# Three graph-attention layers with residual adds and normalization over an edge list

A Trainium2 kernel in raw Bass, and a series of changes to it. Each change is traced through the code, then its result is given.

The kernel alternates a node phase and an edge phase for three layers, and every engine runs its own queue, ordered against the others only by hand-written semaphores. In a node phase `tiles` walks tiles of 128 nodes in two alternating buffers: SP loads rows, PE transposes and multiplies by the weights, ACT copies results out of PSUM, DVE combines and normalizes, and Pool stores the rows of `tab[l]`. In an edge phase Pool gathers sixteen table rows blocks per group into one half of `G`, the halves alternating by `b`, while PE, ACT and DVE form attention weights and add per-item sums into `acc`. `seg_done` counts finished items, and Pool waits on it before it refills a half of `G`. `carry_wait` is a one-column Pool add into `pool_pad` that stands behind a wait so that a Pool instruction takes that wait.

## The inputs

The reference program's inputs, by name, type and shape:

~~~text
x: float32 [6250, 256]
src: int32 [100000]
dst: int32 [100000]
L0_gnn_Wl1: float32 [256, 256]
L0_gnn_Wr1: float32 [256, 256]
L0_gnn_att1: float32 [4, 64]
L0_gnn_b1: float32 [256]
L0_gnn_Wl2: float32 [256, 256]
L0_gnn_Wr2: float32 [256, 256]
L0_gnn_att2: float32 [4, 64]
L0_gnn_b2: float32 [256]
L1_gnn_W: float32 [8, 256, 32]
L1_gnn_a: float32 [8, 64]
~~~

## The kernel

This version passes the check below. Parts that the changes do not touch are left out, as marked.

~~~python
from contextlib import ExitStack
import concourse.bass as bass
from concourse import mybir
P = 128
GI = 16
D = 256
ROW = D + 8
BIG = 1e30
SLOPE = 0.2
EPS = 1e-5
ALU = mybir.AluOpType
ACT = mybir.ActivationFunctionType
AX = mybir.AxisListType
F32 = mybir.dt.float32
BF16 = mybir.dt.bfloat16
I32 = mybir.dt.int32
DVE = mybir.EngineType.DVE
PE = mybir.EngineType.PE
def sizes(n_nodes, n_edges):
    tiles = -(-n_nodes // P)
    chunks = n_edges // P + 1
    while (chunks + tiles - 1) % (2 * GI):
        chunks += 1
    return tiles, chunks, chunks + tiles - 1
def cut(n):
    blocks = next(b for b in range(1, n + 1) if n % b == 0 and n // b <= P)
    return blocks, n // blocks
def gnn_program(nc, x, src, dst, wl1, wr1, att1, b1, wl2, wr2, att2, b2, w_gat, a_gat, out):
    N = out.shape[0]
    CHUNKS = dst.shape[0]
    TILES = x.shape[0] // P
    ITEMS = CHUNKS + TILES - 1
    NG = ITEMS // GI
    NB, BS = cut(ITEMS)
    CB, CS = cut(CHUNKS)
    assert NG % 2 == 0 and NG >= 4 and N % P and TILES >= 4
    FB = 4
    LAST = N - (TILES - 1) * P
    tab = [nc.dram_tensor(f"table{l}", (TILES * P, ROW), F32, kind="Internal").ap() for l in range(3)]
    hx_dram = nc.dram_tensor("hx_dram", (TILES * P, D), F32, kind="Internal").ap()
    rel_dram = nc.dram_tensor("rel_dram", (ITEMS, P), BF16, kind="Internal").ap()
    key_dram = nc.dram_tensor("key_dram", (ITEMS * P + 2,), F32, kind="Internal").ap()
    flag_dram = nc.dram_tensor("flag_dram", (ITEMS, 4 * P), F32, kind="Internal").ap()
    with ExitStack() as ctx:
        def sb(name, shape, dt=F32):
            return ctx.enter_context(nc.sbuf_tensor(name, shape, dt))
        def psum(name, shape):
            return ctx.enter_context(nc.psum_tensor(name, shape, F32))
        def sem(name):
            return ctx.enter_context(nc.semaphore(name))
# ... lines 51 to 54 left out
        G = sb("gathered", [P, 2, GI, ROW])
# ... lines 56 to 66 left out
        DT = sb("DT", [P, 2, GI * P], BF16)
        Dm = sb("Dm", [P, 4, P])
        Z = sb("Z", [P, 2, D])
# ... lines 70 to 88 left out
        def in_g(*shape):
            words = 1
            for n in shape:
                words *= n
            a = G[:].rearrange("p b i r -> p (b i r)")[:, g_at[0]:g_at[0] + words]
            g_at[0] += words
            return a if len(shape) == 1 else a.rearrange("p (a c) -> p a c", a=shape[0])
        W = in_g(2, 544)
        attb = in_g(2, D)
        bias = in_g(D)
        wtmp = in_g(D)
        hbuf = in_g(2, D)
        hT = in_g(2, D)
        r1 = in_g(ROW)
        zs = in_g(D)
        own = in_g(2, ROW)
        res = in_g(2, D)
        tmp = in_g(2, D)
        ex = in_g(2, D)
        pos = in_g(2, D)
        nd = in_g(4, 8 * TILES)
        xls = sb("xls", [P, 2, ROW])
        xr = sb("xr", [P, 2, ROW])
        small = sb("small", [P, 8, 8])
        pool_pad = sb("pool_pad", [P, 2])
        pX = psum("pX", [P, 2, 512])
        pZ = psum("pZ", [P, 2, 512])
        pS = psum("pS", [P, 2, 512])
        pL = psum("pL", [P, 512])
        pM = psum("pM", [P, 512])
        at = [0]
        def carve(words):
            a = acc_mem[:, at[0]:at[0] + words]
            at[0] += words
            assert at[0] <= acc_mem.shape[1]
            return a
        g_src = carve(NB * P).bitcast(I32)[0:BS].rearrange("p (b e) -> p b e", b=NB)
        g_dst = carve(NB * P).bitcast(I32)[0:BS].rearrange("p (b e) -> p b e", b=NB)
        dstf = carve(NB * P)[0:BS].rearrange("p (b e) -> p b e", b=NB)
        rel = carve(NB * P)[0:BS].rearrange("p (b e) -> p b e", b=NB)
# ... lines 129 to 134 left out
        KI = max(ITEMS, P)
# ... lines 136 to 206 left out
        def heads(l):
            return 8 if l == 2 else 4
        def flags_need(l, gh, b):
            H = heads(l)
            n = gh + 1 + (l * (NG // 2) if l < 2 else 0)
            return flags_in[l // 2][b], n * (16 * H)
        def landed_need(l, gh):
            return (gh + (l * (NG // 2) + 1)) * 16
        def groups(eng, l, body):
            body(0, 0, True, False)
            if l == 0:
                body(0, 1, True, True)
                body(1, 0, True, True)
            with eng.Fori(1 if l == 0 else 0, NG // 2 - 1) as j:
                body(j, 1, True, True)
                body(j + 1, 0, True, True)
            body(NG // 2 - 1, 1, True, True)
            body(NG // 2, 0, False, True)
        HALF = [(TILES + 1) // 2, TILES // 2]
        def tiles(eng, now, behind, last=None):
            def step(t, b, h, ahead=True, back=True):
                if now and ahead:
                    now(t, b, h)
                if behind and back:
                    behind(t - 1, 1 - b, h if b else h - 1)
                if last and ahead:
                    last(t, b, h)
            step(0, 0, 0, back=False)
            step(1, 1, 0)
            step(2, 0, 1)
            step(3, 1, 1)
            with eng.Fori(2, max(3, TILES // 2)) as j:
                step(j * 2, 0, j)
                step(j * 2 + 1, 1, j)
            if TILES % 2:
                step(TILES - 1, 0, TILES // 2)
            step(TILES, TILES % 2, TILES // 2, ahead=False)
        def static(v):
            return isinstance(v, int)
        def per_h(ap, H):
            return ap[:, 0:GI * H].rearrange("p (h i) -> p i h", h=H)
        SECOND = {7: (0, 1), 8: (2, 3), 9: (4, 5), 10: (6, 7), 11: (8, 9), 12: (10, 11), 13: (12, 13), 14: (14,), 15: (15,)}
        @block.sync
        def _(sp):
            with nc.allow_non_contiguous_dma(reason="one column of dst, once"):
                sp.dma_start(ki[0:CS, 0, 0:CB], dst[:, P - 1:P].rearrange("(j p) o -> p (j o)", p=CS)).then_inc(pre_ld, 16)
            def weights(l):
# ... lines 254 to 269 left out
                        sp.dma_start(bias, (b1, b2)[l - 1].partition_broadcast(P)).then_inc(w_in, 16)
            def attention_blocks(l):
                att = (att1, att2)[l]
                with nc.allow_non_contiguous_dma(reason="256 attention weights as columns"):
                    for h in range(4):
                        r, q = h % 2, h // 2
                        sp.dma_start(attblk[r * 64:(r + 1) * 64, q, h:h + 1],
                                     att[h:h + 1, :].rearrange("o c -> c o")).then_inc(att_in, 16)
            def rows(t):
                return bass.ds(t * P, P)
            def node_loads(l):
                def load(t, b, h):
                    if not (static(t) and t < 2):
                        if l == 0:
                            sp.wait_ge(h_turned, t - 1)
                        elif l == 1:
                            sp.wait_ge(acc_read, t - 1)
                        else:
                            sp.wait_ge(var_ready, t + ((l - 2) * TILES - 1))
                    if l == 0:
                        sp.dma_start(hbuf[:, b, :], x[rows(t), :]).then_inc(h_in[b], 16)
                    if l in (1, 2):
                        sp.dma_start(own[:, b, :], tab[l - 1][rows(t), :]).then_inc(own_in[b], 16)
                    if l in (2, 3):
                        sp.dma_start(res[:, b, :], (x if l == 2 else hx_dram)[rows(t), :]).then_inc(res_in[b], 16)
                tiles(sp, load, None)
            def group_loads(l):
                H = heads(l)
                def body(gh, b):
                    G1 = gh * 2 + (b + l * NG)
                    if not (static(G1) and G1 < 2):
                        sp.wait_ge(s_oh, G1 - 1)
                    k0 = (gh * 2 + b) * GI
                    sp.dma_start(DT[:, b, :], rel_dram[bass.ds(k0, GI), :].rearrange("k e -> (k e)").partition_broadcast(P)).then_inc(relb_in[b], 16)
                    if not (static(G1) and G1 < 2):
                        sp.wait_ge(s_m, G1 - 1)
                    for h in range(H):
                        sp.dma_start(flags[h * GI:(h + 1) * GI, b].rearrange("p f e -> p (f e)"),
                                     flag_dram[bass.ds(k0, GI), :]).then_inc(flags_in[l // 2][b], 16)
# ... lines 309 to 319 left out
            sp.dma_start(flat, key).then_inc(pre_key, 16)
            sp.dma_start(key_dram[0:1], zeros[0:1, 0:1]).then_inc(pre_key, 16)
            sp.dma_start(key_dram[1 + ITEMS * P:2 + ITEMS * P], zeros[0:1, 0:1]).then_inc(pre_key, 16)
            sp.wait_ge(pre_key, 48)
            sp.wait_ge(pre_act, 3)
# ... lines 325 to 343 left out
        def _(pool):
            nc.gpsimd.memset(ones[:], 1.0)
            nc.gpsimd.memset(ones_b[:], 1.0)
            nc.gpsimd.memset(zeros[:], 0.0)
            nc.gpsimd.memset(xls[:], 0.0)
            nc.gpsimd.memset(attblk[:], 0.0).then_inc(pre_ones, 1)
            nc.gpsimd.iota(iota_k_i, [[1, KI]], base=0, channel_multiplier=0)
            nc.gpsimd.iota(ki[:, 1, 0:CB], [[CS, CB]], base=0, channel_multiplier=1)
            nc.gpsimd.iota(ki[:, 2, 0:NB], [[BS, NB]], base=0, channel_multiplier=1).then_inc(pre_iota, 1)
            pool.wait_ge(pre_v, PV_COL)
            for b in range(NB):
                for to, frm in ((g_dst, dst), (g_src, src)):
                    nc.gpsimd.indirect_dma_start(
                        out=to[:, b, :], out_offset=None, in_=frm,
                        in_offset=bass.IndirectOffsetOnAxis(ap=ki[0:BS, 0, b:b + 1], axis=0)).then_inc(pre_gather, 16)
            def carry_wait(word=0):
                nc.gpsimd.tensor_tensor(pool_pad[:, word:word + 1], zeros[:, 0:1], zeros[:, 0:1], ALU.add)
            def node_pool(l):
                cols = slice(D, ROW) if l == 2 else slice(0, ROW)
                def clear(t, b, h):
                    if not (static(t) and t == 0 and l == 1):
                        pool.wait_ge(acc_zero, t + (l - 1) * TILES)
                    pool.wait_ge(acc_read, t + ((l - 1) * TILES + 1))
                    carry_wait(1)
                    nc.gpsimd.tensor_copy(acc[:, bass.ds(t, 1), :].rearrange("p o r -> p (o r)"), zeros[:]).then_inc(acc_zero, 1)
                def keep(t, b, h):
                    T = t + l * TILES
                    pool.wait_ge(xls_ready, T + 1)
                    pool.dma_start(tab[l][bass.ds(t * P, P), :], xls[:, b, :]).then_inc(stored[b], 16)
                    if l == 2:
                        pool.wait_ge(h_ready, t + (TILES + 1))
                        pool.dma_start(hx_dram[bass.ds(t * P, P), :], hbuf[:, b, :]).then_inc(hx_stored[b], 16)
                    if l < 2:
                        pool.wait_ge(self_ready, T + 1)
                    else:
                        pool.wait_ge(xr_ready, T + 1)
                    part = [x3[:, bass.ds(t, 1), s, cols].rearrange("p o r -> p (o r)") for s in range(3)]
                    nc.gpsimd.tensor_copy(part[0], xr[:, b, cols]).then_inc(split_step, 1)
                    pool.wait_ge(split_step, T * 3 + 1)
                    carry_wait()
                    nc.gpsimd.tensor_tensor(r1[:, cols], xr[:, b, cols], part[0], ALU.subtract).then_inc(split_step, 1)
                    pool.wait_ge(split_step, T * 3 + 2)
                    nc.gpsimd.tensor_copy(part[1], r1[:, cols]).then_inc(split_step, 1)
                    pool.wait_ge(split_step, T * 3 + 3)
                    carry_wait()
                    nc.gpsimd.tensor_tensor(part[2], r1[:, cols], part[1], ALU.subtract).then_inc(split_done, 1)
                tiles(pool, clear if l else None, keep)
                pool.wait_ge(mm_done, (l + 1) * TILES)
                pool.wait_ge(split_done, (l + 1) * TILES)
                if l > 0:
                    pool.wait_ge(h_ready, l * TILES)
                if l == 2:
                    for b in range(2):
                        pool.wait_ge(hx_stored[b], 16 * HALF[b])
                for b in range(2):
                    pool.wait_ge(stored[b], 16 * HALF[b] * (l + 1))
            def gathers(l):
                def body(gh, b, fresh):
                    G1 = gh * 2 + (b + l * NG)
                    k0 = (gh * 2 + b) * GI
                    if not fresh:
                        pool.wait_ge(seg_done, G1 * GI - GI)
                    nc.gpsimd.tensor_copy(idx[:, b, :], src_items[:, bass.ds(k0, GI)]).then_inc(idx_ready, 1)
                    pool.wait_ge(idx_ready, G1 + 1)
                    carry_wait()
                    for i in range(GI):
                        nc.gpsimd.indirect_dma_start(
                            out=G[:, b, i, :], out_offset=None, in_=tab[l],
                            in_offset=bass.IndirectOffsetOnAxis(ap=idx[:, b, i:i + 1], axis=0)).then_inc(landed[b][i], 16)
                body(0, 0, l == 0)
                body(0, 1, l == 0)
                with pool.Fori(1, NG // 2) as j:
                    body(j, 0, False)
                    body(j, 1, False)
            for l in range(3):
                node_pool(l)
                if l == 0:
                    pool.wait_ge(pre_v, PV_END)
                gathers(l)
            def store_out(t, b, h):
                pool.wait_ge(h_ready, t + (2 * TILES + 1))
                if static(t) and t == TILES - 1:
                    pool.dma_start(out[t * P:N, :], hbuf[0:LAST, b, :]).then_inc(out_stored[b], 16)
                else:
                    pool.dma_start(out[bass.ds(t * P, P), :], hbuf[:, b, :]).then_inc(out_stored[b], 16)
            tiles(pool, None, store_out)
            for b in range(2):
                pool.wait_ge(out_stored[b], 16 * HALF[b])
        @block.scalar
        def _(act):
            act.wait_ge(pre_pe, 2)
            for b in range(NB):
                ins = nc.scalar.activation(t_row[0:1, b * BS:(b + 1) * BS], pX[0:1, b // FB, (b % FB) * BS:(b % FB + 1) * BS], ACT.Copy)
            ins.then_inc(pre_act, 1)
            act.wait_ge(pre_pe, 3)
            for b in range(NB):
                ins = nc.scalar.activation(rel_items[:, b * BS:(b + 1) * BS], pZ[:, b // FB, (b % FB) * BS:(b % FB + 1) * BS], ACT.Copy)
            ins.then_inc(pre_act, 1)
            act.wait_ge(pre_pe, 4)
            for b in range(NB):
                ins = nc.scalar.activation(src_items[:, b * BS:(b + 1) * BS], pS[:, b // FB, (b % FB) * BS:(b % FB + 1) * BS], ACT.Copy)
            ins.then_inc(pre_act, 1)
            act.wait_ge(pre_pe, 5)
            for b in range(NB):
                at_b = slice((b % FB) * BS, (b % FB + 1) * BS)
                ins = nc.scalar.activation(last_items[:, b * BS:(b + 1) * BS], pS[:, b // FB, at_b], ACT.Copy)
            ins.then_inc(pre_act, 1)
            def node_act(l):
                def now(t, b, h):
                    T = t + l * TILES
                    if l == 1:
                        act.wait_ge(o_ready, t + 1)
                        if not (static(t) and t < 2):
                            act.wait_ge(h_ready, t - 1)
                        nc.scalar.activation(pos[:, b, :], tmp[:, b, :], ACT.Relu)
                        nc.scalar.activation(ex[:, b, :], tmp[:, b, :], ACT.Relu, scale=-1.0).then_inc(elu_neg, 1)
                        act.wait_ge(elu_neg, t + 1)
                        nc.scalar.activation(ex[:, b, :], ex[:, b, :], ACT.Exp, scale=-1.0).then_inc(elu_exp, 1)
                    if l >= 2:
                        act.wait_ge(var_ready, t + ((l - 2) * TILES + 1))
                        nc.scalar.activation(small[:, 4 * b + 3, 2:3], small[:, 4 * b + 3, 1:2], ACT.Sqrt).then_inc(std_ready, 1)
                def turned(t, b, h):
                    act.wait_ge(h_turned, t + (l * TILES + 1))
                    if not (l == 0 and static(t) and t < 2):
                        act.wait_ge(mm_done, t + (l * TILES - 1))
                    nc.scalar.activation(hT[:, b, :], pZ[:, b, 0:D], ACT.Copy).then_inc(ht_ready, 1)
                def products(t, b, h):
                    T = t + l * TILES
                    act.wait_ge(mm_done, T + 1)
                    if not (l == 0 and static(t) and t < 2):
                        act.wait_ge(stored[b], (h + l * HALF[b]) * 16)
                        act.wait_ge(split_done, T - 1)
                    width = ROW if l == 2 else D + 4
                    nc.scalar.activation(xls[:, b, 0:width], pX[:, b, 0:width], ACT.Copy).then_inc(xls_ready, 1)
                    if l < 2:
                        nc.scalar.activation(xr[:, b, 0:D + 4], pS[:, b, 0:D + 4], ACT.Copy).then_inc(xr_ready, 1)
                    else:
                        nc.scalar.activation(xr[:, b, D:ROW], pX[:, b, ROW:ROW + 8], ACT.Copy).then_inc(xr_ready, 1)
                if l == 0:
                    tiles(act, turned, products)
                elif l == 1:
                    tiles(act, now, products, turned)
                elif l == 2:
                    tiles(act, now, lambda t, b, h: (turned(t, b, h), products(t, b, h)))
                else:
                    tiles(act, now, None)
            def edge_act(l):
                H = heads(l)
                def body(gh, b, first, second):
                    G1 = gh * 2 + (b + l * NG)
                    Gq = G1 - 1
                    q0 = (gh * 2 + b) * GI - GI
                    c = 1 - b
                    def relu(i):
                        act.wait_ge(zt_done, G1 * GI + (i + 1))
                        if not (static(G1) and G1 == 0 and i < 2):
                            act.wait_ge(log_done, G1 * GI + (i - 1))
                        nc.scalar.activation(reluT[:, i % 2, :], pZ[:, i % 2, 0:D], ACT.Relu).then_inc(relu_done, 1)
                    for i in range(GI):
                        if first and l < 2:
                            act.wait_ge(z_done, G1 * GI + (i + 1))
                            nc.scalar.activation(exs[:, b, i, :], pX[:, i % 2, D:ROW], ACT.Copy).then_inc(exs_done, 1)
                            if i >= 1:
                                relu(i - 1)
                        if second and i == 2:
                            rows_of = arow[0:1, :, 0:H * (GI + 1)].rearrange("o r (h k) -> o r h k", h=H)
                            act.wait_ge(s_ab, Gq + 1)
                            ends = pM[0:1, :].rearrange("o (r n) -> o r n", r=4)[:, :, 0:GI * H].rearrange("o r (h k) -> o r h k", h=H)
                            for r in range(2):
                                nc.scalar.activation(rows_of[:, r, :, 1:GI + 1], ends[:, r], ACT.Copy)
                            for r in range(2, 4):
                                ins = nc.scalar.activation(rows_of[:, r, :, 0:GI], ends[:, r], ACT.Copy)
                            ins.then_inc(s_arow, 1)
                        if second and i == 5:
                            act.wait_ge(s_d, Gq + 1)
                            nc.scalar.activation(fr[0:1, 2, 0:H], fr[0:1, 1, 0:H], ACT.Exp).then_inc(s_fx, 1)
                            nc.scalar.activation(G[:, c, :, D:D + H], per_h(dif, H), ACT.Exp).then_inc(s_w, 1)
                            if l < 2:
                                nc.scalar.activation(dself[:, 0:GI * H], dself[:, 0:GI * H], ACT.Exp).then_inc(s_ws, 1)
                    if first and l < 2:
                        relu(GI - 1)
# ... lines 525 to 530 left out
        def _(pe):
# ... lines 532 to 539 left out
            def row_turn(bank, colf):
                for b in range(NB):
                    mm = nc.tensor.transpose(bank[0:1, b // FB, (b % FB) * BS:(b % FB + 1) * BS], colf(b), ident[0:BS, 0:BS])
                return mm
            def block_turn(bank, tile):
                for b in range(NB):
                    mm = nc.tensor.transpose(bank[:, b // FB, (b % FB) * BS:(b % FB + 1) * BS], tile[:, b, :], ident[0:BS, 0:BS])
                return mm
            row_turn(pX, lambda b: kf[0:BS, b:b + 1]).then_inc(pre_pe, 1)
            pe.wait_ge(pre_v, PV_REL)
            block_turn(pZ, rel).then_inc(pre_pe, 1)
# ... lines 551 to 555 left out
            def node_pe(l):
                pe.wait_ge(w_ready, l + 1)
                def turn_h(t, b, h):
                    T = t + l * TILES
                    if l == 0:
                        pe.wait_ge(h_in[b], (h + 1) * 16)
                    else:
                        pe.wait_ge(h_ready, t + ((l - 1) * TILES + 1))
                    if not (l == 0 and static(t) and t < 2):
                        pe.wait_ge(ht_ready, T - 1)
                    for q in range(2):
                        mm = nc.tensor.transpose(pZ[:, b, q * P:(q + 1) * P], hbuf[:, b, q * P:(q + 1) * P], ident[:])
                    mm.then_inc(h_turned, 1)
                def products(t, b, h):
                    T = t + l * TILES
                    pe.wait_ge(ht_ready, T + 1)
                    if not (l == 0 and static(t) and t < 2):
                        pe.wait_ge(xr_ready, T - 1)
                    width = 272 if l == 2 else D + 4
                    for q in range(2):
                        mm = nc.tensor.matmul(pX[:, b, 0:width], hT[:, b, q * P:(q + 1) * P], W[:, q, 0:width],
                                              start=(q == 0), stop=(q == 1))
                    if l < 2:
                        for q in range(2):
                            mm = nc.tensor.matmul(pS[:, b, 0:D + 4], hT[:, b, q * P:(q + 1) * P], W[:, q, D + 4:2 * D + 8],
                                                  start=(q == 0), stop=(q == 1))
                    mm.then_inc(mm_done, 1)
                if l == 0:
                    tiles(pe, turn_h, products)
                else:
                    tiles(pe, None, products, turn_h)
            def edge_pe(l):
                H = heads(l)
                pe.wait_ge(split_done, (l + 1) * TILES)
                pe.wait_ge(xr_ready, (l + 1) * TILES)
                if l < 2:
                    pe.wait_ge(s_wl, l + 1)
                def body(gh, b, first, second):
                    G1 = gh * 2 + (b + l * NG)
                    Gq = G1 - 1
                    k0 = (gh * 2 + b) * GI
                    c = 1 - b
                    if first:
                        _, tk = nc.values_load_multi_w_load_instructions(
                            t_row[0:1, bass.ds(k0, GI)], engines=(PE,), min_val=0, max_val=TILES - 1,
                            skip_runtime_bounds_check_because="t_k is a tile number by construction")
                        pe.wait_ge(dt_ready, G1 + 1)
                    def expand(i):
                        if l < 2:
                            if not (static(G1) and G1 == 0 and i < 2):
                                pe.wait_ge(z_done, G1 * GI + (i - 1))
                                pe.wait_ge(exs_done, G1 * GI + (i - 1))
                            to, cols = pX[:, i % 2, 0:ROW], slice(0, ROW)
                        else:
# ... lines 610 to 615 left out
                    def turn(i):
                        pe.wait_ge(z_done, G1 * GI + (i + 1))
                        if not (static(G1) and G1 == 0 and i < 2):
                            pe.wait_ge(relu_done, G1 * GI + (i - 1))
                        for q in range(2):
                            mm = nc.tensor.transpose(pZ[:, i % 2, q * P:(q + 1) * P], Z[:, i % 2, q * P:(q + 1) * P], ident[:])
                        mm.then_inc(zt_done, 1)
                    def score(i):
                        pe.wait_ge(relu_done, G1 * GI + (i + 1))
                        for q in range(2):
                            mm = nc.tensor.matmul(pL[:, i * H:(i + 1) * H], reluT[:, i % 2, q * P:(q + 1) * P],
                                                  attblk[:, q, :], start=(q == 0), stop=(q == 1))
                        mm.then_inc(log_done, 1)
# ... lines 629 to 675 left out
        def _(dve):
            v = nc.vector
            n_pre = [0]
            def pre(ins, mark=None):
                n_pre[0] += 1
                ins.then_inc(pre_v, 1)
                dve.wait_ge(pre_v, n_pre[0])
                assert mark is None or mark == n_pre[0], (mark, n_pre[0])
# ... lines 684 to 730 left out
            def wlink(ins):
                n_w[0] += 1
                ins.then_inc(wchain, 1)
                dve.wait_ge(wchain, n_w[0])
            def prepare_weights(l):
                dve.wait_ge(w_in, W_IN[l])
                H = heads(l)
                C = D // H
# ... lines 739 to 748 left out
            def node_dve(l):
                H = heads(l - 1)
                HT = H * TILES
                PER = NODE_STEPS[l]
# ... lines 753 to 755 left out
                def link(ins, t):
                    n[0] += 1
                    ins.then_inc(node_step, 1)
                    dve.wait_ge(node_step, t * PER + (base + n[0]))
                def dlink(ins):
                    n_den[0] += 1
                    ins.then_inc(den_step, 1)
                    dve.wait_ge(den_step, n_den[0])
                def denominators():
                    den = acc[:, :, D:D + H]
                    if l < 3:
                        ws = acc[:, :, D + 4:D + 8]
                        dlink(v.tensor_tensor(den1, den, ws, ALU.add))
                        dlink(v.tensor_scalar(e0, den1, 0.0, None, ALU.is_equal))
                        dlink(v.tensor_tensor(wsx, ws, e0, ALU.add))
                        dlink(v.scalar_tensor_tensor(den1, den1, 1e-16, e0, ALU.add, ALU.add))
                    else:
                        dlink(v.tensor_scalar(e0, den, 0.0, None, ALU.is_equal))
                        dlink(v.tensor_tensor(den1, den, e0, ALU.add))
                    dlink(v.reciprocal(rd, den1))
                def hv(ap):
                    return ap.rearrange("p (h c) -> p h c", h=H)
                def of_tile(ap, t):
                    return ap[:, bass.ds(t, 1), :].rearrange("p o h -> p (o h)").unsqueeze(2).to_broadcast([P, H, D // H])
                def combine(t, b, h):
                    n[0] = 0
                    num = acc[:, bass.ds(t, 1), 0:D].rearrange("p o r -> p (o r)")
                    to = tmp[:, b, :]
                    if not (static(t) and t < 2):
                        dve.wait_ge(h_ready, t + ((l - 1) * TILES - 1))
                    if l < 3:
                        dve.wait_ge(own_in[b], (h + (l - 1) * HALF[b] + 1) * 16)
                        link(v.tensor_tensor(hv(to), hv(own[:, b, 0:D]), of_tile(wsx, t), ALU.mult), t)
                        v.tensor_tensor(to, to, num, ALU.add).then_inc(acc_read, 1)
                        dve.wait_ge(acc_read, t + ((l - 1) * TILES + 1))
                        link(v.tensor_tensor(hv(to), hv(to), of_tile(rd, t), ALU.mult), t)
                    else:
                        v.tensor_tensor(hv(to), hv(num), of_tile(rd, t), ALU.mult).then_inc(acc_read, 1)
                        dve.wait_ge(acc_read, t + (2 * TILES + 1))
                    if l == 1:
                        v.tensor_tensor(to, to, bias, ALU.add).then_inc(o_ready, 1)
                        return
                    if l == 2:
                        link(v.tensor_tensor(to, to, bias, ALU.add), t)
                    dve.wait_ge(res_in[b], (h + (l - 2) * HALF[b] + 1) * 16)
                    link(v.tensor_tensor(to, to, res[:, b, :], ALU.add), t)
                    link(v.bn_stats(small[:, 4 * b, 0:6], to), t)
                    v.memset(small[:, 4 * b + 2, 7:8], 0.0)
                    link(v.bn_aggr(small[:, 4 * b + 1, 0:2], small[:, 4 * b, 0:6]), t)
                    v.tensor_scalar(small[:, 4 * b + 3, 1:2], small[:, 4 * b + 1, 1:2], EPS, None, ALU.add).then_inc(var_ready, 1)
                    assert n[0] == PER, (l, n[0])
                def elu(t, b, h):
                    dve.wait_ge(elu_exp, t + 1)
                    if not (static(t) and t < 2):
                        dve.wait_ge(h_turned, t + (l * TILES - 1))
                    v.scalar_tensor_tensor(hbuf[:, b, :], ex[:, b, :], -1.0, pos[:, b, :], ALU.add, ALU.add).then_inc(h_ready, 1)
                def normalize(t, b, h):
                    U = t + ((l - 2) * TILES + 1)
# ... lines 814 to 824 left out
                def self_score(t, b, h):
                    T = t + l * TILES
                    for k in range(3):
                        if k == 0:
                            dve.wait_ge(xls_ready, T + 1)
                            dve.wait_ge(xr_ready, T + 1)
                            if not (static(t) and t == 0 and l == 0):
                                dve.wait_ge(self_ready, T)
                            ins = v.tensor_tensor(zs, xls[:, b, 0:D], xr[:, b, 0:D], ALU.add)
                        elif k == 1:
                            ins = v.scalar_tensor_tensor(zs, zs, SLOPE, zs, ALU.mult, ALU.max)
                        else:
                            ins = v.tensor_tensor(zs, zs, attb[:, 0, :], ALU.mult)
                        ins.then_inc(self_step, 1)
                        dve.wait_ge(self_step, T * 3 + (k + 1))
                    v.tensor_reduce(xr[:, b, D + 4:ROW], zs.rearrange("p (h c) -> p h c", h=4), AX.X, ALU.add).then_inc(self_ready, 1)
                if l > 0:
                    denominators()
                if l == 0:
                    tiles(dve, None, self_score)
                elif l == 1:
                    tiles(dve, combine, self_score, elu)
                else:
                    tiles(dve, combine, normalize)
            n_den = [0]
            def edge_dve(l):
                H = heads(l)
                HG = H * GI
                RW = H * (GI + 1)
                if l < 2:
                    dve.wait_ge(att_in, 64 * (l + 1))
                    v.tensor_scalar(attblk[:], attblk[:], 1.0 - SLOPE, None, ALU.mult).then_inc(s_wl, 1)
                rows_of = arow[0:1, :, 0:RW].rearrange("o r (h k) -> o r h k", h=H)
                if l > 0:
                    dve.wait_ge(acc_zero, l * TILES)
                    v.memset(arow[:], -BIG).then_inc(pre_acc, 1)
                    dve.wait_ge(pre_acc, l)
                def spread(gh, b):
                    dve.wait_ge(relb_in[b], landed_need(l, gh))
                    v.tensor_scalar(DT[:, b, :], DT[:, b, :], iota_part[:, 0:1], None, ALU.is_equal).then_inc(dt_ready, 1)
                spread(0, 0)
                def body(gh, b, first, second):
# ... lines 867 to 876 left out
                    def acc_at(n):
                        return acc[:, bass.ds(tq[n], 1), :].rearrange("p o r -> p (o r)")
                    def add(n):
                        dve.wait_ge(seg_done, Gq * GI + (n + 1))
                        if n > 0:
                            dve.wait_ge(acc_done, Gq * GI + n)
                        v.tensor_tensor(acc_at(n), acc_at(n), pS[:, n % 2, 0:ROW], ALU.add).then_inc(acc_done, 1)
                    for i in range(GI):
                        if first and l < 2:
                            dve.wait_ge(landed[b][i], landed_need(l, gh))
                            dve.wait_ge(x_done, G1 * GI + (i + 1))
                            if not (static(G1) and G1 == 0 and i < 2):
                                dve.wait_ge(zt_done, G1 * GI + (i - 1))
                            v.tensor_tensor(Z[:, i % 2, :], G[:, b, i, 0:D], pX[:, i % 2, 0:D], ALU.add).then_inc(z_done, 1)
                        if second:
                            if i == 1:
                                pl = (pL[:, 0:HG] if l < 2 else pX[:, c, 0:HG]).rearrange("p (i h) -> p i h", h=H)
                                if l < 2:
# ... lines 895 to 899 left out
                                    dve.wait_ge(s_l2, Gq + 1)
                                    v.tensor_tensor(per_h(cand, H), per_h(lr, H), exs[:, c, :, 4:8], ALU.max).then_inc(s_cand, 1)
                                else:
                                    dve.wait_ge(x_done, Gq * GI + GI)
# ... lines 904 to 906 left out
                                    dve.wait_ge(s_l1, Gq + 1)
                                    v.scalar_tensor_tensor(cand[:, 0:HG], lr[:, 0:HG], SLOPE, lr[:, 0:HG], ALU.mult, ALU.max).then_inc(s_cand, 1)
                            if i == 2:
                                dve.wait_ge(s_lt, Gq + 1)
                                dve.wait_ge(*flags_need(l, qh, c))
                                v.tensor_tensor_scan(F1[0:HG, :], flags[0:HG, c, 0, :], pM[0:HG, 0:P], -BIG, ALU.add, ALU.max)
                                v.tensor_tensor_scan(B1[0:HG, ::-1], flags[0:HG, c, 1, ::-1], pM[0:HG, 0:P][:, ::-1], -BIG, ALU.add, ALU.max).then_inc(s_scan, 1)
                            if i == 3:
                                dve.wait_ge(s_arow, Gq + 1)
                                v.tensor_tensor_scan(Fout[0:1, 0:RW], arow[0:1, 0, 0:RW], arow[0:1, 1, 0:RW], -BIG, ALU.add, ALU.max)
                                v.tensor_tensor_scan(Bout[0:1, 0:RW][:, ::-1], arow[0:1, 2, 0:RW][:, ::-1], arow[0:1, 3, 0:RW][:, ::-1],
                                                     -BIG, ALU.add, ALU.max).then_inc(s_car, 1)
                                dve.wait_ge(s_car, Gq + 1)
                                v.tensor_copy(carry_in[0:1, 0, 0:HG].rearrange("o (h k) -> o h k", h=H),
# ... lines 921 to 982 left out
PV_CMP, PV_COL, PV_REL, PV_FLAG, PV_END = 7, 12, 23, 29, 31
W_IN = [48, 112, 192]
NODE_STEPS = [0, 2, 6, 3]
def kernel(**inputs):
# ... lines 987 to 1004 left out
    aps = [nc.dram_tensor(f"in_{k}", a.shape, mybir.dt.from_np(a.dtype), kind="ExternalInput").ap() for k, a in arrays.items()]
    out = nc.dram_tensor("out_0", (n, D), F32, kind="ExternalOutput").ap()
# ... lines 1007 to 1010 left out
~~~

## The check

Each version is built for the chip and then run in the instruction-level simulator with its race detector on. The run must end, and the outputs must be finite and agree with the reference within bounds. A version can fail by a data race (a PSUM bank conflict among them), a semaphore race, a deadlock, NaN or inf, wrong values, a read of memory that it has not written, or a refusal by the build. The simulator fills memory that was never written with NaN and refuses most reads of bytes that still belong to an earlier tile.

## Change 1, to the kernel above

~~~diff
--- before.py
+++ after.py
@@ -401,12 +401,17 @@
                 def body(gh, b, fresh):
                     G1 = gh * 2 + (b + l * NG)
                     k0 = (gh * 2 + b) * GI
+                    def free(upto):
+                        pool.wait_ge(seg_done, G1 * GI - (2 * GI - upto))
                     if not fresh:
-                        pool.wait_ge(seg_done, G1 * GI - GI)
+                        free(4)
                     nc.gpsimd.tensor_copy(idx[:, b, :], src_items[:, bass.ds(k0, GI)]).then_inc(idx_ready, 1)
                     pool.wait_ge(idx_ready, G1 + 1)
                     carry_wait()
                     for i in range(GI):
+                        if i % 4 == 0 and i > 0 and not fresh:
+                            free(i + 4)
+                            carry_wait()
                         nc.gpsimd.indirect_dma_start(
                             out=G[:, b, i, :], out_offset=None, in_=tab[l],
                             in_offset=bass.IndirectOffsetOnAxis(ap=idx[:, b, i:i + 1], axis=0)).then_inc(landed[b][i], 16)
~~~

The change splits the single wait on seg_done in gathers into four, one before each run of four gathers, with a carry_wait after each. Two things are to be checked: whether each count in free(upto) means that the slots of G about to be overwritten have had their last read, and whether successive carry_wait writes to pool_pad[:, 0:1] are ordered by a wait.

`body` for group `G1` refills the half `G[:, b]` that group `G1 - 2` used. DVE's `add(n)` waits for `seg_done` at `Gq * GI + (n + 1)`, so the count rises by one per item. `free(upto)` waits for `G1 * GI - (2 * GI - upto)`, which is `(G1 - 2) * 16 + upto`. The calls with 4, 8, 12 and 16 stand before gathers 0–3, 4–7, 8–11 and 12–15, so every slot's item is finished before its refill.

The added `carry_wait()` takes the default `word=0`, like the one behind the `idx_ready` wait. At `G1 = 2` the earlier call writes `pool_pad[:, 0:1]` and increments nothing; `idx_ready` covers Pool only through the `tensor_copy` ahead of that write. Four gathers follow, then `free(8)` waits for `seg_done` 8, which counts items of group 0 and says nothing of that write.

The second write of the column is therefore unordered after the first, a write-after-write race. A chip would not be harmed: each Pool core writes its own partitions in queue order, and both writes store 0 + 0.

Verdict: it fails with a data race.

Result: the version failed with a data race.

~~~text
RaceCondition: Single-core race (core 0)
WRITE(pool_pad) without proper synchronization with prior op WRITE(pool_pad) which is Pool instruction #410, but this WRITE is only synchronized with Pool instructions through #409.
Prior Instruction I-803 :  PL TensorTensor wait:S[idx_ready]>=R[Pool_tmp_800] out=[dt.float32@pool_pad_set:[[2, 128], [1, 1]]] in=[dt.float32@zeros_set:[[264, 128], [1, 1]], dt.float32@zeros_set:[[264, 128], [1, 1]]] op=AluOpType.add 
Current Instruction I-819 :  PL TensorTensor wait:S[seg_done]>=R[Pool_tmp_816] out=[dt.float32@pool_pad_set:[[2, 128], [1, 1]]] in=[dt.float32@zeros_set:[[264, 128], [1, 1]], dt.float32@zeros_set:[[264, 128], [1, 1]]] op=AluOpType.add 
~~~

## Change 2, to the kernel above

~~~diff
--- before.py
+++ after.py
@@ -110,7 +110,7 @@
         xls = sb("xls", [P, 2, ROW])
         xr = sb("xr", [P, 2, ROW])
         small = sb("small", [P, 8, 8])
-        pool_pad = sb("pool_pad", [P, 2])
+        pool_pad = sb("pool_pad", [P, 8])
         pX = psum("pX", [P, 2, 512])
         pZ = psum("pZ", [P, 2, 512])
         pS = psum("pS", [P, 2, 512])
@@ -401,12 +401,17 @@
                 def body(gh, b, fresh):
                     G1 = gh * 2 + (b + l * NG)
                     k0 = (gh * 2 + b) * GI
+                    def free(upto):
+                        pool.wait_ge(seg_done, G1 * GI - (2 * GI - upto))
                     if not fresh:
-                        pool.wait_ge(seg_done, G1 * GI - GI)
+                        free(4)
                     nc.gpsimd.tensor_copy(idx[:, b, :], src_items[:, bass.ds(k0, GI)]).then_inc(idx_ready, 1)
                     pool.wait_ge(idx_ready, G1 + 1)
                     carry_wait()
                     for i in range(GI):
+                        if i % 4 == 0 and i > 0 and not fresh:
+                            free(i + 4)
+                            carry_wait()
                         nc.gpsimd.indirect_dma_start(
                             out=G[:, b, i, :], out_offset=None, in_=tab[l],
                             in_offset=bass.IndirectOffsetOnAxis(ap=idx[:, b, i:i + 1], axis=0)).then_inc(landed[b][i], 16)
~~~

The change widens pool_pad to eight columns and splits the wait on seg_done in gathers into four, each followed by a carry_wait and four gathers. Two things are to be checked: whether every carry_wait write to its word of pool_pad is ordered after the previous write there, and whether each free(upto) count covers the last read of the G slots that follow.

`pool_pad` has eight columns, but `def carry_wait(word=0)` picks the column, and both calls in `body` pass no word. Every non-fresh body thus writes `pool_pad[:, 0:1]` four times: once behind `pool.wait_ge(idx_ready, G1 + 1)` and once each at `i` = 4, 8 and 12. None of these adds has a `then_inc`. `idx_ready` reports the `tensor_copy` issued before the first add, and the wait ahead of the second add is on `seg_done`, which tracks items of group `G1 - 2`.

The Trainium skill's "GPSIMD Engine Reference" says that an instruction's completion gates only what waits on its semaphore. No wait up to `i` = 4 covers the first add, so the add there races with it on column 0. Only the detector's rule is broken: each core writes its own partitions in order, and the value is always 0.

The `seg_done` counts hold. At `G1 = 5`, `free(12)` waits for 80 - 20 = 60, that is twelve items of group 3, before gathers 8–11 refill slots 8–11.

Verdict: it fails with a data race.

Result: the version failed with a data race.

~~~text
RaceCondition: Single-core race (core 0)
WRITE(pool_pad) without proper synchronization with prior op WRITE(pool_pad) which is Pool instruction #410, but this WRITE is only synchronized with Pool instructions through #409.
Prior Instruction I-803 :  PL TensorTensor wait:S[idx_ready]>=R[Pool_tmp_800] out=[dt.float32@pool_pad_set:[[8, 128], [1, 1]]] in=[dt.float32@zeros_set:[[264, 128], [1, 1]], dt.float32@zeros_set:[[264, 128], [1, 1]]] op=AluOpType.add 
Current Instruction I-819 :  PL TensorTensor wait:S[seg_done]>=R[Pool_tmp_816] out=[dt.float32@pool_pad_set:[[8, 128], [1, 1]]] in=[dt.float32@zeros_set:[[264, 128], [1, 1]], dt.float32@zeros_set:[[264, 128], [1, 1]]] op=AluOpType.add 
~~~

## Change 3, to the kernel above

~~~diff
--- before.py
+++ after.py
@@ -110,7 +110,7 @@
         xls = sb("xls", [P, 2, ROW])
         xr = sb("xr", [P, 2, ROW])
         small = sb("small", [P, 8, 8])
-        pool_pad = sb("pool_pad", [P, 2])
+        pool_pad = sb("pool_pad", [P, 1])
         pX = psum("pX", [P, 2, 512])
         pZ = psum("pZ", [P, 2, 512])
         pS = psum("pS", [P, 2, 512])
@@ -223,19 +223,15 @@
             body(NG // 2 - 1, 1, True, True)
             body(NG // 2, 0, False, True)
         HALF = [(TILES + 1) // 2, TILES // 2]
-        def tiles(eng, now, behind, last=None):
+        def tiles(eng, now, behind):
             def step(t, b, h, ahead=True, back=True):
                 if now and ahead:
                     now(t, b, h)
                 if behind and back:
                     behind(t - 1, 1 - b, h if b else h - 1)
-                if last and ahead:
-                    last(t, b, h)
             step(0, 0, 0, back=False)
             step(1, 1, 0)
-            step(2, 0, 1)
-            step(3, 1, 1)
-            with eng.Fori(2, max(3, TILES // 2)) as j:
+            with eng.Fori(1, TILES // 2) as j:
                 step(j * 2, 0, j)
                 step(j * 2 + 1, 1, j)
             if TILES % 2:
@@ -282,10 +278,10 @@
                     if not (static(t) and t < 2):
                         if l == 0:
                             sp.wait_ge(h_turned, t - 1)
-                        elif l == 1:
-                            sp.wait_ge(acc_read, t - 1)
                         else:
-                            sp.wait_ge(var_ready, t + ((l - 2) * TILES - 1))
+                            sp.wait_ge(acc_read, t + ((l - 1) * TILES - 1))
+                            if l > 1:
+                                sp.wait_ge(var_ready, t + ((l - 2) * TILES - 1))
                     if l == 0:
                         sp.dma_start(hbuf[:, b, :], x[rows(t), :]).then_inc(h_in[b], 16)
                     if l in (1, 2):
@@ -356,15 +352,13 @@
                     nc.gpsimd.indirect_dma_start(
                         out=to[:, b, :], out_offset=None, in_=frm,
                         in_offset=bass.IndirectOffsetOnAxis(ap=ki[0:BS, 0, b:b + 1], axis=0)).then_inc(pre_gather, 16)
-            def carry_wait(word=0):
-                nc.gpsimd.tensor_tensor(pool_pad[:, word:word + 1], zeros[:, 0:1], zeros[:, 0:1], ALU.add)
+            def carry_wait():
+                nc.gpsimd.tensor_tensor(pool_pad[:], zeros[:, 0:1], zeros[:, 0:1], ALU.add)
             def node_pool(l):
                 cols = slice(D, ROW) if l == 2 else slice(0, ROW)
                 def clear(t, b, h):
-                    if not (static(t) and t == 0 and l == 1):
-                        pool.wait_ge(acc_zero, t + (l - 1) * TILES)
                     pool.wait_ge(acc_read, t + ((l - 1) * TILES + 1))
-                    carry_wait(1)
+                    carry_wait()
                     nc.gpsimd.tensor_copy(acc[:, bass.ds(t, 1), :].rearrange("p o r -> p (o r)"), zeros[:]).then_inc(acc_zero, 1)
                 def keep(t, b, h):
                     T = t + l * TILES
@@ -482,7 +476,7 @@
                 if l == 0:
                     tiles(act, turned, products)
                 elif l == 1:
-                    tiles(act, now, products, turned)
+                    tiles(act, lambda t, b, h: (now(t, b, h), turned(t, b, h)), products)
                 elif l == 2:
                     tiles(act, now, lambda t, b, h: (turned(t, b, h), products(t, b, h)))
                 else:
@@ -580,10 +574,7 @@
                             mm = nc.tensor.matmul(pS[:, b, 0:D + 4], hT[:, b, q * P:(q + 1) * P], W[:, q, D + 4:2 * D + 8],
                                                   start=(q == 0), stop=(q == 1))
                     mm.then_inc(mm_done, 1)
-                if l == 0:
-                    tiles(pe, turn_h, products)
-                else:
-                    tiles(pe, None, products, turn_h)
+                tiles(pe, turn_h, products)
             def edge_pe(l):
                 H = heads(l)
                 pe.wait_ge(split_done, (l + 1) * TILES)
@@ -843,9 +834,23 @@
                 if l == 0:
                     tiles(dve, None, self_score)
                 elif l == 1:
-                    tiles(dve, combine, self_score, elu)
+                    tiles_elu(combine, self_score, elu)
                 else:
                     tiles(dve, combine, normalize)
+            def tiles_elu(combine, self_score, elu):
+                def step(t, b, h):
+                    combine(t, b, h)
+                    if not (static(t) and t == 0):
+                        self_score(t - 1, 1 - b, h if b else h - 1)
+                    elu(t, b, h)
+                step(0, 0, 0)
+                step(1, 1, 0)
+                with dve.Fori(1, TILES // 2) as j:
+                    step(j * 2, 0, j)
+                    step(j * 2 + 1, 1, j)
+                if TILES % 2:
+                    step(TILES - 1, 0, TILES // 2)
+                self_score(TILES - 1, (TILES - 1) % 2, (TILES - 1) // 2)
             n_den = [0]
             def edge_dve(l):
                 H = heads(l)
~~~

The change removes `last` from tiles, reorders the layer-1 node steps, narrows pool_pad to one column, drops clear's acc_zero wait and adds an acc_read wait to node_loads. Two things are to be checked: whether every write of pool_pad by carry_wait is ordered after the one before, and whether the layer-1 waits among self_score, elu, turn_h, turned and products form no cycle.

`pool_pad` now has one column, and `gathers` and `clear` both write it through `carry_wait()`. The last body of `gathers(0)` writes it after its `idx_ready` wait, without an increment, and then issues sixteen gathers. `node_pool(1)` follows with `clear(0, 0, 0)`, which waits for `acc_read` 1 and writes the column again. DVE's `combine(0)` raises `acc_read`. The gathers' `landed` counts report DMA data, and `idx_ready` reports the `tensor_copy` before the first write, so no wait covers that write. The two writes race, though a chip would only store 0 twice.

Layer 1 also holds a cycle, at step 1. ACT's `turned(1)` waits for `h_turned` `TILES + 2` from PE's `turn_h(1)`. That waits for `h_ready` 2 from DVE's `elu(1)`, which stands behind `self_score(0)`. `self_score(0)` waits for `xls_ready` `TILES + 1` from ACT's `products(0)`, queued behind `turned(1)`.

The race is met first, because `clear(0, 0, 0)` waits only for `combine(0)`, which belongs to step 0.

Verdict: it fails with a data race.

Result: the version failed with a data race.

~~~text
RaceCondition: Single-core race (core 0)
WRITE(pool_pad) without proper synchronization with prior op WRITE(pool_pad) which is Pool instruction #1292, but this WRITE is only synchronized with Pool instructions through #1291.
Prior Instruction I-837 :  PL TensorTensor wait:S[idx_ready]>=R[Pool_tmp_834] out=[dt.float32@pool_pad_set:[[1, 128], [1, 1]]] in=[dt.float32@zeros_set:[[264, 128], [1, 1]], dt.float32@zeros_set:[[264, 128], [1, 1]]] op=AluOpType.add 
Current Instruction I-889 :  PL TensorTensor wait:S[acc_read]>=1 out=[dt.float32@pool_pad_set:[[1, 128], [1, 1]]] in=[dt.float32@zeros_set:[[264, 128], [1, 1]], dt.float32@zeros_set:[[264, 128], [1, 1]]] op=AluOpType.add 
~~~

## Change 4, to the kernel above

~~~diff
--- before.py
+++ after.py
@@ -282,10 +282,10 @@
                     if not (static(t) and t < 2):
                         if l == 0:
                             sp.wait_ge(h_turned, t - 1)
-                        elif l == 1:
-                            sp.wait_ge(acc_read, t - 1)
                         else:
-                            sp.wait_ge(var_ready, t + ((l - 2) * TILES - 1))
+                            sp.wait_ge(acc_read, t + ((l - 1) * TILES - 1))
+                            if l > 1:
+                                sp.wait_ge(var_ready, t + ((l - 2) * TILES - 1))
                     if l == 0:
                         sp.dma_start(hbuf[:, b, :], x[rows(t), :]).then_inc(h_in[b], 16)
                     if l in (1, 2):
~~~

The change makes node_loads wait on acc_read in layers 1 to 3, and in layers 2 and 3 on var_ready as well. Two things are to be checked: whether acc_read reaches t + ((l - 1) * TILES - 1) without needing the load that waits for it, and whether own[:, b, :] and res[:, b, :] have had their last read once these waits pass.

DVE's `combine` raises `acc_read` once per tile in layers 1, 2 and 3, so tile `t - 2` of layer `l` brings it to `t + ((l - 1) * TILES - 1)`, the count that load `t` awaits. At `l = 2`, `t = 2` this is `TILES + 1`, given by `combine(0)`. That call waits for `own_in[0]` at `(HALF[0] + 1) * 16`: the layer-1 loads plus load 0, before which `load` itself has no wait. Later tiles likewise need `own_in[b]` and `res_in[b]` only through load `t - 2`. In layers 2 and 3 `combine` waits on `acc_read` before it issues the add that raises `var_ready`, so the `var_ready` wait already implies the new one and no circle arises.

Load `t` reuses buffer `b` of tile `t - 2`. `combine` reads `own[:, b, 0:D]` inside `link`, which waits for that read before the `acc_read` add. It reads `res[:, b, :]` in a later `link`, again waited for before `var_ready` reaches `t + ((l - 2) * TILES - 1)`. Both reads precede the overwriting loads.

Verdict: it passes the check.

Result: the version passed the check.

## Change 5, to the kernel above

~~~diff
--- before.py
+++ after.py
@@ -110,7 +110,7 @@
         xls = sb("xls", [P, 2, ROW])
         xr = sb("xr", [P, 2, ROW])
         small = sb("small", [P, 8, 8])
-        pool_pad = sb("pool_pad", [P, 2])
+        pool_pad = sb("pool_pad", [P, 8])
         pX = psum("pX", [P, 2, 512])
         pZ = psum("pZ", [P, 2, 512])
         pS = psum("pS", [P, 2, 512])
@@ -401,8 +401,10 @@
                 def body(gh, b, fresh):
                     G1 = gh * 2 + (b + l * NG)
                     k0 = (gh * 2 + b) * GI
+                    def free(upto):
+                        pool.wait_ge(seg_done, G1 * GI - (2 * GI - upto))
                     if not fresh:
-                        pool.wait_ge(seg_done, G1 * GI - GI)
+                        free(4)
                     nc.gpsimd.tensor_copy(idx[:, b, :], src_items[:, bass.ds(k0, GI)]).then_inc(idx_ready, 1)
                     pool.wait_ge(idx_ready, G1 + 1)
                     carry_wait()
~~~

The change widens pool_pad to eight columns and has gathers wait once, through free(4), for a seg_done count twelve lower than before. Two things are to be checked: whether earlier gathers have finished reading idx[:, b, :] when tensor_copy overwrites it, and whether all sixteen slots of G[:, b] have had their last read before the gathers that overwrite them are issued.

In layer 0 at `G1 = 2`, `free(4)` waits for `seg_done` 32 - 28 = 4. The earlier readers of `idx[:, 0, :]` are the sixteen gathers of group 0. DVE waits for each `landed[b][i]` before raising `z_done`, and ACT waits for all sixteen `z_done` counts in group 0's body. Only in the next body does ACT write the weights into `G[:, c, :, D:D + H]`. The sums that `seg_done` reports contain those weights, since `add(n)` puts them in the columns of `acc` that `denominators` calls `den`. The `idx` reads are over.

The same sums read `G[:, 0, n, :]`, one item per `seg_done` count, as `add(n)` waits for `Gq * GI + (n + 1)`. Count 4 covers items 0–3. The loop then issues all sixteen gathers with no further wait. Gather 4 writes `G[:, 0, 4, :]`, although item 4 is finished only at count 5.

The Trainium skill's "DMA: Bandwidth & Descriptors" says that DMA engines do not wait on semaphores. The gather can overwrite slot 4 while PE still reads it, a race on `gathered`.

Verdict: it fails with a data race.

Result: the version failed with a data race.

~~~text
RaceCondition: Single-core race (core 0)
WRITE(gathered) without proper synchronization with prior op READ(gathered) which is PE instruction #575, but this WRITE is only synchronized with PE instructions through #567. The current op is SDMA packets on SWDGE queue 0 (qPoolDynamic) engines 0,1,2,3,4,5,6,7,8,9,10,11,12,13,14,15 (#101 on engine 0).
Prior Instruction I-4454 :  PE Matmult wait:S[acc_done]>=3 out=[dt.float32@pS_set:[[1024, 128], [1, 264]]] in=[dt.float32@gathered_set+1056:[[8448, 128], [1, 264]], dt.float32@Dm_set:[[512, 128], [1, 128]]] start_tensor_calc=True stop_tensor_calc=True tile_size=(128, 128) tile_position=(0, 0)  update:S[seg_done]++1
[cut]
~~~
